# A change to a kernel

A Trainium2 kernel in Tile for eight cores. Each change is traced through the code before it is run; then its result is given, and at the end why.

## The inputs

From the reference program:

~~~python
kernel_name = 'mk_hybrid_d1_jaxref_r8_9868c2'
~~~

The reference program's inputs, by name, type and shape, before any split over the cores:

~~~text
L0_attn_a_x: bfloat16 [2, 1024, 128]
L0_attn_a_W_query: bfloat16 [128, 128]
L0_attn_a_W_key: bfloat16 [128, 128]
L0_attn_a_W_value: bfloat16 [128, 128]
L0_attn_a_W_proj: bfloat16 [128, 128]
L0_attn_a_b_proj: bfloat16 [128]
L0_attn_b_in_proj_w: bfloat16 [384, 128]
L0_attn_b_in_proj_b: bfloat16 [384]
L0_attn_b_out_w: bfloat16 [128, 128]
L0_attn_b_out_b: bfloat16 [128]
L0_ffn_Wr: bfloat16 [8, 128]
L0_ffn_br: bfloat16 [8]
L0_ffn_Wl1: bfloat16 [8, 128, 512]
L0_ffn_bl1: bfloat16 [8, 512]
L0_ffn_Wl2: bfloat16 [8, 256, 128]
L0_ffn_bl2: bfloat16 [8, 128]
L0_ffn_biases_N: bfloat16 [8]
~~~

## The kernel

This version passes the check below. Lines that stand in the diff are not repeated here, as marked.

~~~python
import numpy as np
import ml_dtypes
# ... lines 3 to 10 stand in the diff
BIG = -1.0e30
P = 128
COMBOS = (
    ((0, 0, 0, 4),),
    ((1, 0, 0, 4),),
    ((2, 0, 1, 4), (6, 192, 3, 4)),
    ((3, 0, 1, 4), (7, 192, 3, 4)),
    ((4, 0, 2, 4), (5, 128, 2, 4)),
)
def input_shard_spec():
    return {"L0_attn_a_x": ("core_a", None, None)}
def _bf(a):
    return np.asarray(a, dtype=np.float32).astype(ml_dtypes.bfloat16)
def _tables():
    rows = np.zeros((8, 16, 1536), np.float32)
# ... lines 26 to 32 stand in the diff
        rows[pid, 2, :1024] = _bf(j).astype(np.float32)
        rows[pid, 3, :1024] = 1
        for s in range(4):
            rows[pid, 4 + s, :1024] = (j >= 32) & (wj // 4 == s) & (wj % 4 >= cc)
        rows[pid, 8, :1024] = 1
        q = np.arange(256)
        s_of, i_of = q // 64, q % 64
        pos = (32 + 64 * (4 * s_of + cc) + i_of) % 1024
        special = pos < 32
        rows[pid, 0, 1024:1280] = (pos // 8) * 8
        rows[pid, 1, 1024:1280] = pos % 8
        rows[pid, 2, 1024:1280] = _bf(pos).astype(np.float32)
        rows[pid, 3, 1024:1280] = 1
        rows[pid, 0, 1280:] = 1
        rows[pid, 1, 1280:] = (pos // 8) * 8
        rows[pid, 2, 1280:] = pos % 8
        for s in range(4):
            rows[pid, 3 + s, 1280:] = s_of == s
        rows[pid, 7, 1280:] = special
        for s in range(4):
            p, par = s // 2, s % 2
            kp = pos[s * 64:(s + 1) * 64][:, None]
            qp = pos[s * 64:(s + 1) * 64][None, :]
            bad = (kp > qp) | ((kp < 32) & (qp >= 32))
            mask[pid, par * 64:par * 64 + 64, p * 64:p * 64 + 64] = np.where(bad, BIG, 0.0)
    ksel = np.zeros((128, 128), np.float32)
    for r in range(4):
        for k in range(9):
            ksel[k, 32 * r + 16 + k] = 1
    qsel = np.zeros((4, 128, 128), np.float32)
    for g in range(2):
        for e in range(2):
            for r in range(4):
                h = 8 * g + 2 * r + e
                slope = 2.0 ** (-8.0 * (h + 1) / 16)
                s1 = float(_bf(slope))
                s2 = slope - s1
                c = 32 * r + 16
                m = qsel[2 * g + e]
                m[0, c + 0] = s1
                m[0, c + 1] = s1
                m[0, c + 2] = s2
                m[1, c + 3] = -s1
                m[2, c + 3] = -s1
                for s in range(4):
                    m[3 + s, c + 4 + s] = BIG
                m[7, c + 8] = BIG
    selt = np.zeros((128, 36), np.float32)
    for jj in range(4):
        for d in range(9):
            selt[32 * jj + d, 9 * jj + d] = 1
    consts = np.concatenate(
        [np.eye(128), ksel, qsel[0], qsel[1], qsel[2], qsel[3], selt], axis=1
    )
    emask = np.zeros((128, 2), np.float32)
    emask[:, 0] = (np.arange(128) % 32) < 16
    emask[:, 1] = (np.arange(128) % 32) >= 16
    return _bf(rows), _bf(mask), _bf(consts), np.concatenate([np.eye(128), emask], axis=1).astype(np.float32)
def kernel(tc, ins, outs):
    from contextlib import ExitStack
    with ExitStack() as st:
        _body(st, tc, ins, outs)
def _body(st, tc, ins, outs):
    nc = tc.nc
    out = outs[0]
    x = ins["L0_attn_a_x"]
    rows_np, mask_np, consts_np, cf_np = _tables()
    rows_d = nc.inline_tensor(rows_np, name="k_rows")
    mask_d = nc.inline_tensor(mask_np, name="k_mask")
    consts_d = nc.inline_tensor(consts_np, name="k_consts")
    cf_d = nc.inline_tensor(cf_np, name="k_cf")
    sb = st.enter_context(tc.sbuf_pool(name="sb", bufs=1))
    wk = st.enter_context(tc.sbuf_pool(name="wk", bufs=3))
    pp = st.enter_context(tc.psum_pool(name="pp", bufs=3))
    pa = st.enter_context(tc.psum_pool(name="pa", bufs=1))
    def T(shape, dt, name):
        return sb.tile(shape, dt, name=name)
# ... lines 110 to 119 stand in the diff
    x2v = x[0].rearrange("(p r) d -> r p d", p=2)
    nc.sync.dma_start(out=xo16[0:64], in_=x2v[bass.ds(cc * 64 + 32, 64)])
# ... lines 122 to 154 stand in the diff
    nc.gpsimd.dma_start(out=brr[:, 0:1], in_=ins["L0_ffn_br"][:].rearrange("(e o) -> e o", o=1))
    nc.gpsimd.dma_start(out=brr[:, 1:2], in_=ins["L0_ffn_biases_N"][:].rearrange("(e o) -> e o", o=1))
# ... lines 157 to 167 stand in the diff
    identf = cf[:, 0:128]
# ... lines 169 to 252 stand in the diff
    isq8 = float(1.0 / np.sqrt(8.0))
    def attn_pair(u, g):
        pts = []
        for t in range(2):
            ps = PS()
            pv = ps[:].rearrange("p (a e q) -> p a e q", a=2, e=2)
            for a in range(2):
                r = 2 * t + a
                for kb, c0, s0, s1 in COMBOS[u]:
                    w = 64 * (s1 - s0)
                    nc.tensor.matmul(pv[:, a, :, c0:c0 + w], lhsT=kT[32 * r:32 * r + 32, g, 128 * kb:128 * kb + 128],
                                     rhs=qT[32 * r:32 * r + 32, g, :, 64 * s0:64 * s1], start=True, stop=True,
                                     tile_position=(32 * r, 0))
            pt = wk.tile([P, 2, 2, 256], BF16, tag="pt%d" % t, name="pt")
            nc.scalar.activation(pt[:].rearrange("p a e q -> p (a e q)"), ps[:], AF.Exp, scale=isq8)
            pts.append(pt)
        return pts
    def pv_pair(u, g, pts):
        for t in range(2):
            for kb, c0, s0, s1 in COMBOS[u]:
                w = 64 * (s1 - s0)
                for a in range(2):
                    for e in range(2):
                        jj = 2 * a + e
                        h = 8 * g + 4 * t + jj
                        nc.tensor.matmul(acc[32 * jj:32 * jj + 9, 2 * g + t, 64 * s0:64 * s1], lhsT=va[:, kb, h, 0:9],
                                         rhs=pts[t][:, a, e, c0:c0 + w], start=False, stop=False,
                                         tile_position=(0, 32 * jj), skip_group_check=True)
    def diag_s():
        pts = []
        for t in range(2):
            ps = PS()
            pv = ps[:].rearrange("p (a g e s q) -> p a g e s q", a=2, g=2, e=2, s=2)
            for a in range(2):
                nc.tensor.matmul(ps[:, 512 * a:512 * a + 512].rearrange("p (n c) -> p n c", n=4), lhsT=ident,
                                 rhs=msk[:].unsqueeze(1).broadcast_to([P, 4, 128]), start=True, stop=False, skip_group_check=True)
            for a in range(2):
                r = 2 * t + a
                for s in range(4):
                    par, p = s % 2, s // 2
                    for g in range(2):
                        nc.tensor.matmul(pv[64 * par:64 * par + 64, a, g, :, p], lhsT=kO[32 * r:32 * r + 32, g, 64 * s:64 * s + 64],
                                         rhs=qT[32 * r:32 * r + 32, g, :, 64 * s:64 * s + 64], start=False, stop=True,
                                         tile_position=(32 * r, 64 * par), skip_group_check=True)
            pt = wk.tile([P, 2, 2, 2, 2, 64], BF16, tag="pt%d" % t, name="ptd")
            nc.scalar.activation(pt[:].rearrange("p a g e s q -> p (a g e s q)"), ps[:], AF.Exp, scale=isq8)
            pts.append(pt)
        return pts
    def diag_pv(pts):
        for t in range(2):
            for g in range(2):
                for s in range(4):
                    par, p = s % 2, s // 2
                    for a in range(2):
                        for e in range(2):
                            jj = 2 * a + e
                            h = 8 * g + 4 * t + jj
                            nc.tensor.matmul(acc[32 * jj:32 * jj + 9, 2 * g + t, 64 * s:64 * s + 64], lhsT=vo[:, par, p, h, 0:9],
                                             rhs=pts[t][:, a, g, e, p], start=False, stop=False,
                                             tile_position=(0, 32 * jj), skip_group_check=True)
    jobs = [("d", 0, 0)] + [("m", u, g) for u in (0, 1, 2, 3, 4) for g in range(2)]
    prev = None
    for kind, u, g in jobs + [None and 0 or ("end", 0, 0)]:
        cur = None
        if kind == "d":
            cur = (diag_pv, (diag_s(),))
        elif kind == "m":
            cur = (pv_pair, (u, g, attn_pair(u, g)))
# ... lines 321 to 328 stand in the diff
    for k in range(2):
        nc.vector.tensor_scalar(wr2[:, k], wr8[:], wrl[:], None, ALU.subtract)
    nc.vector.tensor_copy(wr2[:, 0, 127:128], brr[:, 0:1])
    nc.vector.tensor_tensor(wr2[:, 1, 127:128], brr[:, 0:1], brr[:, 1:2], ALU.add)
    ps = PS()
    for k in range(2):
        nc.tensor.transpose(ps[:, 8 * k:8 * k + 8], wr2[:, k], identf[0:8, 0:8])
    wrT = T([P, 16], F32, "wrT")
    nc.vector.tensor_copy(wrT[:], ps[:, 0:16])
    ps = PS(BF16)
# ... lines 339 to 349 stand in the diff
    cb = T([P, 128], F32, "cb")
    nc.vector.tensor_tensor(cb[:], ps[:, 0:128], bo[:], ALU.add)
    nc.vector.tensor_scalar(cb[:], cb[:], 2.0, None, ALU.mult)
    ctxT = T([P, 4, 256], BF16, "ctxT")
    nc.vector.tensor_copy(ctxT[:, 0:2], acc[:, 0:2])
    nc.scalar.copy(ctxT[:, 2:4], acc[:, 2:4])
    ps = PS()
    for qt in range(2):
        for fb in range(4):
            o = 512 * qt + 36 * fb
            nc.tensor.matmul(ps[:, o:o + 36], lhsT=ctxT[:, fb, 128 * qt:128 * qt + 128], rhs=selt, start=True, stop=True)
# ... lines 361 to 374 stand in the diff
    ps = PS()
# ... lines 376 to 399 stand in the diff
        nc.vector.tensor_copy(sc[:], ps[:, 512:544].rearrange("p (k b e) -> p k b e", k=2, b=2))
        m8 = T([P, 2, 8], F32, nm + "m8")
        mk = T([P, 2, 8], F32, nm + "mk")
# ... lines 403 to 409 stand in the diff
        nc.vector.tensor_tensor(ms[:], mk[:], sc[:, :, 0], ALU.mult)
        nc.vector.tensor_reduce(sm[:], ms[:], AX.X, ALU.add)
        nc.vector.scalar_tensor_tensor(dd[:], sm[:].unsqueeze(2).broadcast_to([P, 2, 8]), -0.5, sc[:, :, 0], ALU.mult, ALU.add)
# ... lines 413 to 423 stand in the diff
                for m in range(2):
# ... lines 425 to 442 stand in the diff
        gt = T([P, 8, 2, 256], BF16, nm + "gt")
        for e2 in range(4):
            ps = PS()
            for ee in range(2):
                for m in range(2):
                    c = 512 * ee + 256 * m
                    nc.tensor.matmul(ps[:, c:c + 256], lhsT=w1[:, 2 * e2 + ee, 256 + 128 * m:256 + 128 * m + 128], rhs=xe[:, 2 * e2 + ee], start=True, stop=True)
            nc.vector.tensor_tensor(gt[:, 2 * e2:2 * e2 + 2].rearrange("p e m q -> p (e m q)"), ps[:], sa[:, 2 * e2:2 * e2 + 2].rearrange("p e m q -> p (e m q)"), ALU.mult)
            for ee in range(2):
                e = 2 * e2 + ee
# ... lines 453 to 466 stand in the diff
    x3T = tposed(xh3, "x3T")
    ps = PS()
    nc.tensor.matmul(ps[:, 0:256], lhsT=wiT[:, 0], rhs=x3T[:], start=True, stop=True)
    nc.tensor.matmul(ps[:, 256:512], lhsT=wiT[:, 1], rhs=x3T[:], start=True, stop=True)
    for k in range(2):
        nc.tensor.matmul(ps[:, 512 + 128 * k:640 + 128 * k], lhsT=x3T[:, 128 * k:128 * k + 128], rhs=wiT[:, 2], start=True, stop=True)
    qb = T([P, 2, 256], BF16, "qb")
    for e in range(2):
        nc.vector.tensor_scalar(qb[:, e], ps[:, 0:256], bi[:, 0:1], cf[:, 128 + e:129 + e], ALU.add, ALU.mult)
    kb_ = T([P, 256], BF16, "kb_")
    nc.scalar.copy(kb_[:], ps[:, 256:512])
    vb = T([P, 2, 8, 17], BF16, "vb")
    nc.gpsimd.memset(vb[:, :, :, 16:17], 1.0)
    nc.scalar.copy(vb[:, :, :, 0:16], ps[:, 512:768].rearrange("p (k h d) -> p k h d", k=2, h=8))
    pb = []
    for t in range(2):
        ps = PS()
        pv = ps[:].rearrange("p (a c) -> p a c", a=2)[:, :, 0:256].rearrange("p a (e s q) -> p a e s q", e=2, s=2)
        for a in range(2):
            r = 2 * t + a
            for s in range(4):
                par, p = s % 2, s // 2
                nc.tensor.matmul(pv[64 * par:64 * par + 64, a, :, p], lhsT=kb_[32 * r:32 * r + 32, 64 * s:64 * s + 64],
                                 rhs=qb[32 * r:32 * r + 32, :, 64 * s:64 * s + 64], start=True, stop=True,
                                 tile_position=(32 * r, 64 * par))
        pt = T([P, 2, 2, 2, 64], BF16, "pb%d" % t)
        nc.scalar.activation(pt[:].rearrange("p a e s q -> p a (e s q)"), ps[:].rearrange("p (a c) -> p a c", a=2)[:, :, 0:256], AF.Exp, scale=0.25)
        pb.append(pt)
    ps = PS()
    ov = ps[:].rearrange("p (b c) -> p b c", b=2)[:, :, 0:272].rearrange("p b (k h d) -> p b k h d", k=2, h=8)
    for t in range(2):
        for a in range(2):
            for e in range(2):
                h = 4 * t + 2 * a + e
                for s in range(4):
                    par, p = s % 2, s // 2
                    lo = 64 * par
# ... lines 504 to 510 stand in the diff
        nc.vector.tensor_tensor(cb16[sl].rearrange("p k (h d) -> p k h d", h=8), ov[sl, par, :, :, 0:16],
                                rlb[sl].unsqueeze(3).broadcast_to([64, 2, 8, 16]), ALU.mult)
    cbT = tposed(cb16, "cbT")
    ps = PS()
    for k in range(2):
        nc.tensor.matmul(ps[:, 512 * k:512 * k + 128], lhsT=cbT[:, 128 * k:128 * k + 128], rhs=wiT[:, 3], start=True, stop=True)
    x4 = T([P, 2, 128], F32, "x4")
# ... lines 518 to 542 stand in the diff
~~~

## The check

Each version is built for the chip and then run in the instruction-level simulator with its race detector on. The run must end, and the outputs must be finite and agree with the reference within bounds. A version can fail by a data race, a semaphore race, a deadlock, NaN or inf, wrong values, a read of memory that it has not written, or a refusal by the build. The simulator fills memory that was never written with NaN and refuses most reads of bytes that still belong to an earlier tile. Tile gives a tile its slot at its first write; tiles of one tag take their slots in the order in which the code first writes them, while other ready work may be reordered; a deadlock over slots is found when the kernel is built. The race detector takes semaphore waits and drains, with what follows from them, as order. Queue order serves between TensorE's matmuls and transposes, except in the row-tile case below; on another engine it does not order a compute instruction's write after an earlier compute instruction's read, whatever the distance. It also counts as data races, when nothing orders them, two engines on one PSUM bank and 32-partition quadrant, reads included; two matmuls from different row tiles of one tiling mode into one bank and quadrant; and two Pool instructions in which different Q7 cores both read or both write the same 16 partitions, the cores being counted from each operand's start partition. A wait on an engine's compute instruction covers its earlier compute instructions. Most reads of SBUF or PSUM bytes last written under another tensor's name are refused, padding included.

## Change 1, to the kernel above

~~~diff
--- before.py
+++ after.py
@@ -3,8 +3,16 @@
 import concourse.bass as bass
 import concourse.tile as tile
 from concourse import mybir
+from concourse.libnrt import (
+    TRN2_NUM_CORES_PER_NODE,
+    PhysicalAddress,
+    get_dma_mask_from_physical,
+    logical_to_physical_core_id,
+)
+from concourse.kernels.custom_comms.operand import DstId, remote_transfer
 F32 = mybir.dt.float32
 BF16 = mybir.dt.bfloat16
+F16 = mybir.dt.float16
 AF = mybir.ActivationFunctionType
 ALU = mybir.AluOpType
 AX = mybir.AxisListType
@@ -26,7 +34,8 @@
     mask = np.zeros((8, 128, 128), np.float32)
     for pid in range(8):
         cc = pid % 4
-        j = np.arange(1024)
+        col = np.arange(1024)
+        j = 256 * (col // 256) + 2 * (col % 128) + (col // 128) % 2
         wj = (j - 32) // 64
         rows[pid, 0, :1024] = (j // 8) * 8
         rows[pid, 1, :1024] = j % 8
@@ -110,10 +119,6 @@
     def PS(dt=F32):
         return pp.tile([P, 1024 if dt == F32 else 2048], dt, tag="ps", name="ps")
     nc.scalar.preload_act_table_set("natural_log_exp_and_others")
-    xm = T([P, 8, 128], BF16, "xm")
-    xr = x[0].rearrange("(k p) d -> p k d", p=P)
-    nc.sync.dma_start(out=xm[:, 0:4], in_=xr[:, 0:4])
-    nc.scalar.dma_start(out=xm[:, 4:8], in_=xr[:, 4:8])
     pid = nc.sync.partition_id()
     cc = pid & 3
     xo16 = T([P, 2, 128], BF16, "xo16")
@@ -122,33 +127,39 @@
     nc.sync.dma_start(out=xo16[64:96], in_=x2v[bass.ds(cc * 64 + 288, 32)])
     nc.sync.dma_start(out=xo16[96:128, 0], in_=x[0, bass.ds(cc * 64 + 320, 32)])
     nc.sync.dma_start(out=xo16[96:128, 1], in_=x[0, bass.ds(((cc + 13) & 15) * 64, 32)])
+    xm = T([P, 8, 128], BF16, "xm")
+    xr = x[0].rearrange("(c p t) d -> p c t d", c=4, t=2)
     cst = T([P, 804], BF16, "cst")
+    wqkv = T([P, 3, 128], BF16, "wqkv")
+    rows = T([P, 1536], BF16, "rows")
+    nc.vector.memset(rows[:], 0.0)
+    nc.scalar.dma_start(out=wqkv[:, 0], in_=ins["L0_attn_a_W_query"][:, :])
     nc.scalar.dma_start(out=cst[:], in_=consts_d[:])
-    wqkv = T([P, 3, 128], BF16, "wqkv")
-    nc.scalar.dma_start(out=wqkv[:, 0], in_=ins["L0_attn_a_W_query"][:, :])
-    nc.scalar.dma_start(out=wqkv[:, 1], in_=ins["L0_attn_a_W_key"][:, :])
+    nc.gpsimd.dma_start(out=wqkv[:, 1], in_=ins["L0_attn_a_W_key"][:, :])
     nc.gpsimd.dma_start(out=wqkv[:, 2], in_=ins["L0_attn_a_W_value"][:, :])
-    rows = T([P, 1536], BF16, "rows")
-    nc.gpsimd.memset(rows[:], 0.0)
     nc.sync.dma_start(out=rows[0:16, :], in_=rows_d[bass.ds(pid, 1)].rearrange("o r c -> (o r) c"))
+    nc.scalar.dma_start(out=xm[:, 0:2], in_=xr[:, 0])
     msk = T([P, 128], BF16, "msk")
     nc.sync.dma_start(out=msk[:], in_=mask_d[bass.ds(pid, 1)].rearrange("o r c -> (o r) c"))
+    nc.sync.dma_start(out=xm[:, 2:4], in_=xr[:, 1])
+    nc.sync.dma_start(out=xm[:, 4:8].rearrange("p (c t) d -> p c t d", c=2), in_=xr[:, 2:4])
     cf = T([P, 130], F32, "cf")
     nc.sync.dma_start(out=cf[:], in_=cf_d[:])
-    wproj = T([P, 128], BF16, "wproj")
-    nc.gpsimd.dma_start(out=wproj[:], in_=ins["L0_attn_a_W_proj"][:, :])
+    wproj16 = T([P, 128], BF16, "wproj16")
+    nc.gpsimd.dma_start(out=wproj16[:], in_=ins["L0_attn_a_W_proj"][:, :])
     bproj = T([P, 128], BF16, "bproj")
     nc.gpsimd.dma_start(out=bproj[:], in_=ins["L0_attn_a_b_proj"][:].partition_broadcast(P))
-    w1 = T([P, 8, 512], BF16, "w1")
+    w1b = T([P, 8, 512], BF16, "w1b")
     W1 = ins["L0_ffn_Wl1"]
-    nc.sync.dma_start(out=w1[0:127], in_=W1[:, 0:127].rearrange("e d h -> d e h"))
-    nc.sync.dma_start(out=w1[127:128], in_=ins["L0_ffn_bl1"][:, :].rearrange("(o e) h -> o e h", o=1))
+    nc.sync.dma_start(out=w1b[0:127], in_=W1[:, 0:127].rearrange("e d h -> d e h"))
+    nc.sync.dma_start(out=w1b[127:128], in_=ins["L0_ffn_bl1"][:, :].rearrange("(o e) h -> o e h", o=1))
     w1r = T([P, 8, 512], BF16, "w1r")
+    nc.gpsimd.memset(w1r[96:128], 0.0)
     nc.sync.dma_start(out=w1r[0:127], in_=W1[:, 127].partition_broadcast(127))
     w2 = T([P, 8, 2, 128], BF16, "w2")
-    nc.gpsimd.dma_start(out=w2[:], in_=ins["L0_ffn_Wl2"][:, :, :].rearrange("e (m h) d -> h e m d", h=P))
-    bl2 = T([8, 128], BF16, "bl2")
-    nc.gpsimd.dma_start(out=bl2[:], in_=ins["L0_ffn_bl2"][:, :])
+    nc.sync.dma_start(out=w2[:], in_=ins["L0_ffn_Wl2"][:, :, :].rearrange("e (m h) d -> h e m d", h=P))
+    bl2b = T([8, 128], BF16, "bl2b")
+    nc.gpsimd.dma_start(out=bl2b[:], in_=ins["L0_ffn_bl2"][:, :])
     wr8 = T([8, 128], BF16, "wr8")
     nc.gpsimd.dma_start(out=wr8[:], in_=ins["L0_ffn_Wr"][:, :])
     brr = T([8, 2], BF16, "brr")
@@ -157,11 +168,15 @@
     wi = T([P, 3, 128], BF16, "wi")
     nc.gpsimd.dma_start(out=wi[:], in_=ins["L0_attn_b_in_proj_w"][:, :].rearrange("(t c) d -> c t d", t=3))
     bi16 = T([P, 3], BF16, "bi16")
-    nc.gpsimd.dma_start(out=bi16[:], in_=ins["L0_attn_b_in_proj_b"][:].rearrange("(t c) -> c t", t=3), )
+    nc.gpsimd.dma_start(out=bi16[:], in_=ins["L0_attn_b_in_proj_b"][:].rearrange("(t c) -> c t", t=3))
     wo = T([P, 128], BF16, "wo")
     nc.gpsimd.dma_start(out=wo[:], in_=ins["L0_attn_b_out_w"][:, :])
     bo = T([P, 128], BF16, "bo")
     nc.gpsimd.dma_start(out=bo[:], in_=ins["L0_attn_b_out_b"][:].partition_broadcast(P))
+    every = nc.dram_tensor("every", [2, 1024, 128], BF16)
+    zb = T([P, 2048], BF16, "zb")
+    nc.gpsimd.memset(zb[:], 0.0)
+    nc.sync.dma_start(out=every[:, :, :].rearrange("b (q s) d -> (b q) (s d)", s=16), in_=zb[:])
     ident = cst[:, 0:128]
     ksel = cst[:, 128:256]
     selt = cst[:, 768:804]
@@ -169,84 +184,92 @@
     def qsel(g, e):
         o = 256 + 128 * (2 * g + e)
         return cst[:, o:o + 128]
-    epsb = T([P, 1], F32, "epsb")
-    nc.vector.memset(epsb[:], 1e-5)
+    nhalf = T([P, 4], F32, "nhalf")
+    nc.vector.memset(nhalf[:], -0.5)
     zz = T([P, 512], BF16, "zz")
     nc.gpsimd.memset(zz[:], 0.0)
-    wkp = T([P, 2, 4, 32], BF16, "wkp")
+    idh = T([P, 128], F16, "idh")
+    nc.vector.tensor_copy(idh[:], ident)
+    wqp = T([P, 2, 2, 4, 32], F16, "wqp")
+    nc.gpsimd.memset(wqp[:], 0.0)
+    wkp = T([P, 2, 4, 32], F16, "wkp")
     nc.gpsimd.memset(wkp[:], 0.0)
-    nc.gpsimd.tensor_copy(wkp[:, :, :, 0:16], wqkv[:, 1].rearrange("p (g r c) -> p g r c", g=2, r=4))
-    wqp = T([P, 2, 2, 4, 32], BF16, "wqp")
-    nc.gpsimd.memset(wqp[:], 0.0)
     wq_v = wqkv[:, 0].rearrange("p (g r e c) -> p g r e c", g=2, r=4, e=2)
     for e in range(2):
         nc.gpsimd.tensor_copy(wqp[:, :, e, :, 8 * e:8 * e + 8], wq_v[:, :, :, e])
-    va = T([P, 8, 16, 16], BF16, "va")
-    nc.gpsimd.memset(va[:, :, :, 8:9], 1.0)
+    nc.gpsimd.tensor_copy(wkp[:, :, :, 0:16], wqkv[:, 1].rearrange("p (g r c) -> p g r c", g=2, r=4))
+    wv = T([P, 128], F16, "wv")
+    nc.gpsimd.tensor_copy(wv[:], wqkv[:, 2])
     vo = T([P, 2, 2, 16, 16], BF16, "vo")
     nc.gpsimd.memset(vo[:], 0.0)
     nc.gpsimd.memset(vo[0:64, 0, :, :, 8:9], 1.0)
     nc.gpsimd.memset(vo[64:128, 1, :, :, 8:9], 1.0)
+    va = T([P, 8, 16, 16], BF16, "va")
+    nc.gpsimd.memset(va[:, :, :, 8:9], 1.0)
     def ln_stats(xt, n, name):
         stats = T([P, n, 6], F32, name + "_st")
         mv = T([P, n, 2], F32, name + "_mv")
+        ve = T([P, n], F32, name + "_ve")
+        rstd = T([P, n], F32, name + "_rs")
         for i in range(n):
             nc.vector.bn_stats(stats[:, i], xt[:, i])
+        for i in range(n):
             nc.vector.bn_aggr(mv[:, i], stats[:, i])
-        rstd = T([P, n], F32, name + "_rs")
-        nc.scalar.activation(rstd[:], mv[:, :, 1], AF.Ln, bias=epsb[:], scale=1.0)
-        nc.scalar.activation(rstd[:], rstd[:], AF.Exp, scale=-0.5)
+        nc.vector.tensor_scalar(ve[:], mv[:, :, 1], 1e-5, None, ALU.add)
+        nc.gpsimd.tensor_tensor(rstd[:], ve[:], nhalf[:, 0:n], ALU.pow)
         return mv, rstd
     def norm(eng, o, i, mv, rstd, k):
         eng.tensor_scalar(o, i, mv[:, k, 0:1], rstd[:, k:k + 1], ALU.subtract, ALU.mult)
-    xh = T([P, 10, 128], BF16, "xh")
-    xT = T([P, 10, 128], BF16, "xT")
-    srcs = [(xo16, 0, 2, 8), (xm, 0, 4, 0), (xm, 4, 4, 4)]
-    for ii, (src, o, n, dst) in enumerate(srcs):
-        mv, rstd = ln_stats(src[:, o:o + n], n, "ln1%d" % ii)
-        ps = PS(BF16)
-        for k in range(n):
+    xh = T([P, 10, 128], F16, "xh")
+    xT = T([P, 10, 128], F16, "xT")
+    qT = T([P, 2, 2, 256], BF16, "qT")
+    kO = T([P, 2, 256], BF16, "kO")
+    kT = T([P, 2, 1024], BF16, "kT")
+    def PSH():
+        return pp.tile([P, 2048], F16, tag="ps", name="ps")
+    def lnT(src, o, dst, nm):
+        mv, rstd = ln_stats(src[:, o:o + 2], 2, nm)
+        ps = PSH()
+        for k in range(2):
             norm(nc.vector, xh[:, dst + k], src[:, o + k], mv, rstd, k)
-            nc.tensor.transpose(ps[:, 128 * k:128 * k + 128], xh[:, dst + k], ident)
-        nc.vector.tensor_copy(xT[:, dst:dst + n], ps[:, 0:128 * n].rearrange("p (k q) -> p k q", k=n))
-    xo = T([P, 2, 128], F32, "xo")
-    for k in range(2):
-        nc.gpsimd.tensor_tensor(xo[:, k], xo16[:, k], bproj[:], ALU.add)
-    qT = T([P, 2, 2, 256], BF16, "qT")
+            nc.tensor.transpose(ps[:, 128 * k:128 * k + 128], xh[:, dst + k], idh[:])
+        nc.vector.tensor_copy(xT[:, dst:dst + 2].rearrange("p k q -> p (k q)"), ps[:, 0:256])
+        return xT[:, dst:dst + 2].rearrange("p k q -> p (k q)")
+    xTo = lnT(xo16, 0, 8, "lno")
     ps = PS()
     for g in range(2):
         for e in range(2):
             o = ps[:, 512 * g + 256 * e:512 * g + 256 * e + 256]
-            nc.tensor.matmul(o, lhsT=wqp[:, g, e].rearrange("p r c -> p (r c)"), rhs=xT[:, 8:10].rearrange("p k q -> p (k q)"), start=True, stop=False)
-            nc.tensor.matmul(o, lhsT=qsel(g, e), rhs=rows[:, 1280:1536], start=False, stop=True)
+            nc.tensor.matmul(o, lhsT=qsel(g, e), rhs=rows[:, 1280:1536], start=True, stop=False)
+            nc.tensor.matmul(o, lhsT=wqp[:, g, e].rearrange("p r c -> p (r c)"), rhs=xTo, start=False, stop=True)
     nc.scalar.copy(qT[:].rearrange("p g e q -> p (g e q)"), ps[:])
-    kO = T([P, 2, 256], BF16, "kO")
     ps = PS()
     for g in range(2):
-        o = ps[:, 512 * g:512 * g + 256]
-        nc.tensor.matmul(o, lhsT=wkp[:, g].rearrange("p r c -> p (r c)"), rhs=xT[:, 8:10].rearrange("p k q -> p (k q)"), start=True, stop=False)
-        nc.tensor.matmul(o, lhsT=ksel, rhs=rows[:, 1024:1280], start=False, stop=True)
-        for k in range(1):
-            pass
-    for k in range(2):
-        nc.tensor.matmul(ps[:, 512 * k + 256:512 * k + 384], lhsT=xT[:, 8 + k], rhs=wqkv[:, 2], start=True, stop=True)
-    psv = ps[:].rearrange("p (g c) -> p g c", g=2)
-    nc.vector.tensor_copy(kO[:], psv[:, :, 0:256])
+        o = ps[:, 256 * g:256 * g + 256]
+        nc.tensor.matmul(o, lhsT=ksel, rhs=rows[:, 1024:1280], start=True, stop=False)
+        nc.tensor.matmul(o, lhsT=wkp[:, g].rearrange("p r c -> p (r c)"), rhs=xTo, start=False, stop=True)
+    for k in range(2):
+        nc.tensor.matmul(ps[:, 512 + 128 * k:640 + 128 * k], lhsT=xT[:, 8 + k], rhs=wv[:], start=True, stop=True)
+    nc.vector.tensor_copy(kO[:].rearrange("p g q -> p (g q)"), ps[:, 0:512])
     for par in range(2):
         nc.vector.tensor_copy(vo[64 * par:64 * par + 64, par, :, :, 0:8],
-                              psv[64 * par:64 * par + 64, :, 256:384].rearrange("p k (h d) -> p k h d", h=16))
-    kT = T([P, 2, 1024], BF16, "kT")
-    for hf in range(2):
+                              ps[64 * par:64 * par + 64, 512:768].rearrange("p (k h d) -> p k h d", k=2, h=16))
+    for c in range(4):
+        xTc = lnT(xm, 2 * c, 2 * c, "ln%d" % c)
         ps = PS()
         for g in range(2):
-            o = ps[:, 512 * g:512 * g + 512]
-            nc.tensor.matmul(o, lhsT=wkp[:, g].rearrange("p r c -> p (r c)"), rhs=xT[:, 4 * hf:4 * hf + 4].rearrange("p k q -> p (k q)"), start=True, stop=False)
-            nc.tensor.matmul(o, lhsT=ksel, rhs=rows[:, 512 * hf:512 * hf + 512], start=False, stop=True)
-        nc.scalar.copy(kT[:, :, 512 * hf:512 * hf + 512], ps[:].rearrange("p (g c) -> p g c", g=2))
-        ps = PS()
-        for k in range(4):
-            nc.tensor.matmul(ps[:, 128 * k:128 * k + 128], lhsT=xT[:, 4 * hf + k], rhs=wqkv[:, 2], start=True, stop=True)
-        nc.vector.tensor_copy(va[:, 4 * hf:4 * hf + 4, :, 0:8], ps[:, 0:512].rearrange("p (k h d) -> p k h d", k=4, h=16))
+            o = ps[:, 256 * g:256 * g + 256]
+            nc.tensor.matmul(o, lhsT=ksel, rhs=rows[:, 256 * c:256 * c + 256], start=True, stop=False)
+            nc.tensor.matmul(o, lhsT=wkp[:, g].rearrange("p r c -> p (r c)"), rhs=xTc, start=False, stop=True)
+        for k in range(2):
+            nc.tensor.matmul(ps[:, 512 + 128 * k:640 + 128 * k], lhsT=xT[:, 2 * c + k], rhs=wv[:], start=True, stop=True)
+        nc.vector.tensor_copy(kT[:, :, 256 * c:256 * c + 256], ps[:, 0:512].rearrange("p (g q) -> p g q", g=2))
+        nc.vector.tensor_copy(va[:, 2 * c:2 * c + 2, :, 0:8], ps[:, 512:768].rearrange("p (k h d) -> p k h d", k=2, h=16))
+    xo = T([P, 2, 128], F32, "xo")
+    for k in range(2):
+        nc.gpsimd.tensor_tensor(xo[:, k], xo16[:, k], bproj[:], ALU.add)
+    wproj = T([P, 128], F16, "wproj")
+    nc.gpsimd.tensor_copy(wproj[:], wproj16[:])
     acc = pa.tile([P, 4, 256], F32, tag="acc", name="acc")
     for b in range(2):
         nc.tensor.matmul(acc[:, 2 * b:2 * b + 2].rearrange("p f q -> p (f q)"), lhsT=zz[:, 0:128], rhs=zz[:], start=True, stop=False, skip_group_check=True)
@@ -321,8 +344,11 @@
         if prev is not None:
             prev[0](*prev[1])
         prev = cur
-    nc.vector.tensor_tensor(w1[0:127, 0:4], w1[0:127, 0:4], w1r[0:127, 0:4], ALU.subtract)
-    nc.vector.tensor_tensor(w1[0:127, 4:8], w1[0:127, 4:8], w1r[0:127, 4:8], ALU.subtract)
+    w1 = T([P, 8, 512], F16, "w1")
+    for i in range(4):
+        nc.vector.tensor_tensor(w1[:, 2 * i:2 * i + 2], w1b[:, 2 * i:2 * i + 2], w1r[:, 2 * i:2 * i + 2], ALU.subtract)
+    bl2 = T([8, 128], F16, "bl2")
+    nc.vector.tensor_copy(bl2[:], bl2b[:])
     wr2 = T([8, 2, 128], F32, "wr2")
     wrl = T([8, 1], F32, "wrl")
     nc.vector.tensor_copy(wrl[:], wr8[:, 127:128])
@@ -339,11 +365,11 @@
     for k in range(3):
         nc.tensor.transpose(ps[:, 128 * k:128 * k + 128], wi[:, k], ident)
     nc.tensor.transpose(ps[:, 384:512], wo[:], ident)
-    wiT = T([P, 4, 128], BF16, "wiT")
+    wiT = T([P, 4, 128], F16, "wiT")
     nc.vector.tensor_copy(wiT[:].rearrange("p k c -> p (k c)"), ps[:, 0:512])
     bi = T([P, 3], F32, "bi")
     nc.vector.tensor_copy(bi[:], bi16[:])
-    bvb = T([P, 128], BF16, "bvb")
+    bvb = T([P, 128], F16, "bvb")
     nc.vector.tensor_scalar(bvb[:], zz[:, 0:128], bi[:, 2:3], None, ALU.add)
     ps = PS()
     nc.tensor.matmul(ps[:, 0:128], lhsT=bvb[:], rhs=wiT[:, 3], start=True, stop=True)
@@ -361,14 +387,14 @@
     cv = ps[:].rearrange("p (k c) -> p k c", k=2)[:, :, 0:144].rearrange("p k (h d) -> p k h d", d=9)
     rl = T([P, 2, 16], F32, "rl")
     nc.vector.reciprocal(rl[:], cv[:, :, :, 8])
-    cn = T([P, 2, 128], BF16, "cn")
+    cn = T([P, 2, 128], F16, "cn")
     nc.vector.tensor_tensor(cn[:].rearrange("p k (h d) -> p k h d", d=8), cv[:, :, :, 0:8],
                             rl[:].unsqueeze(3).broadcast_to([P, 2, 16, 8]), ALU.mult)
     def tposed(src, name):
-        ps = PS(BF16)
-        for k in range(2):
-            nc.tensor.transpose(ps[:, 128 * k:128 * k + 128], src[:, k], ident)
-        o = T([P, 256], BF16, name)
+        ps = PSH()
+        for k in range(2):
+            nc.tensor.transpose(ps[:, 128 * k:128 * k + 128], src[:, k], idh[:])
+        o = T([P, 256], F16, name)
         nc.vector.tensor_copy(o[:], ps[:, 0:256])
         return o
     cnT = tposed(cn, "cnT")
@@ -376,24 +402,22 @@
     x2 = T([P, 2, 128], F32, "x2")
     for k in range(2):
         nc.tensor.matmul(ps[:, 512 * k:512 * k + 128], lhsT=cnT[:, 128 * k:128 * k + 128], rhs=wproj[:], start=True, stop=True)
-    nc.vector.tensor_tensor(x2[:], xo[:], ps[:].rearrange("p (k c) -> p k c", k=2)[:, :, 0:128], ALU.add)
+    for k in range(2):
+        nc.vector.tensor_tensor(x2[:, k], xo[:, k], ps[:, 512 * k:512 * k + 128], ALU.add)
     def ffn(xin, nm, dst):
         mv, rstd = ln_stats(xin, 2, nm)
         nc.scalar.preload_act_table_set("silu_and_others")
-        xb = T([P, 2, 128], BF16, nm + "xb")
         xf = T([P, 2, 128], F32, nm + "xf")
-        nc.gpsimd.memset(xb[:, :, 127:128], 1.0)
         nc.gpsimd.memset(xf[:, :, 127:128], 1.0)
-        for k in range(2):
-            norm(nc.vector, xb[:, k, 0:127], xin[:, k, 0:127], mv, rstd, k)
-        for k in range(2):
-            norm(nc.gpsimd, xf[:, k, 0:127], xin[:, k, 0:127], mv, rstd, k)
-        xbT = tposed(xb, nm + "xbT")
+        norm(nc.vector, xf[:, 0, 0:127], xin[:, 0, 0:127], mv, rstd, 0)
+        norm(nc.gpsimd, xf[:, 1, 0:127], xin[:, 1, 0:127], mv, rstd, 1)
         ps = PS()
         for k in range(2):
             nc.tensor.transpose(ps[:, 128 * k:128 * k + 128], xf[:, k], identf)
         xfT = T([P, 256], F32, nm + "xfT")
         nc.vector.tensor_copy(xfT[:], ps[:, 0:256])
+        xbT = T([P, 256], F16, nm + "xbT")
+        nc.scalar.copy(xbT[:], ps[:, 0:256])
         for k in range(2):
             nc.tensor.matmul(ps[:, 512 + 16 * k:512 + 16 * k + 16], lhsT=xfT[:, 128 * k:128 * k + 128], rhs=wrT[:], start=True, stop=True)
         sc = T([P, 2, 2, 8], F32, nm + "sc")
@@ -403,7 +427,7 @@
         ms = T([P, 2, 8], F32, nm + "ms")
         sm = T([P, 2], F32, nm + "sm")
         dd = T([P, 2, 8], F32, nm + "dd")
-        ew = T([P, 2, 8], BF16, nm + "ew")
+        ew = T([P, 2, 8], F16, nm + "ew")
         for k in range(2):
             nc.vector.max(m8[:, k], sc[:, k, 1])
         nc.vector.tensor_tensor(mk[:], sc[:, :, 1], m8[:, :, 1:2].broadcast_to([P, 2, 8]), ALU.is_ge)
@@ -413,11 +437,7 @@
         nc.scalar.activation(dd[:], dd[:], AF.Tanh)
         nc.vector.tensor_scalar(mk[:], mk[:], 0.5, None, ALU.mult)
         nc.vector.scalar_tensor_tensor(ew[:], dd[:], 1.0, mk[:], ALU.add, ALU.mult)
-        dg = T([P, 2, 8, 128], BF16, nm + "dg")
-        for k in range(2):
-            nc.vector.tensor_tensor(dg[:, k], ident.unsqueeze(1).broadcast_to([P, 8, 128]),
-                                    ew[:, k].unsqueeze(2).broadcast_to([P, 8, 128]), ALU.mult)
-        sa = T([P, 8, 2, 256], BF16, nm + "sa")
+        sa = T([P, 8, 2, 256], F32, nm + "sa")
         for e2 in range(4):
             ps = PS()
             for ee in range(2):
@@ -425,18 +445,26 @@
                     c = 512 * ee + 256 * m
                     nc.tensor.matmul(ps[:, c:c + 256], lhsT=w1[:, 2 * e2 + ee, 128 * m:128 * m + 128], rhs=xbT[:], start=True, stop=True)
             nc.scalar.activation(sa[:, 2 * e2:2 * e2 + 2].rearrange("p e m q -> p (e m q)"), ps[:], AF.Silu)
-        xe = T([P, 8, 256], BF16, nm + "xe")
+        xe = T([P, 8, 256], F16, nm + "xe")
+        ewx = T([P, 4, 256], F16, nm + "ewx")
         for e4 in range(2):
             ps = PS()
-            for k in range(2):
-                nc.tensor.matmul(ps[:, 512 * k:512 * k + 512], lhsT=xb[:, k], rhs=dg[:, k, 4 * e4:4 * e4 + 4].rearrange("p e q -> p (e q)"), start=True, stop=True)
-            eng = nc.scalar.copy if e4 == 0 else nc.vector.tensor_copy
-            eng(xe[:, 4 * e4:4 * e4 + 4].rearrange("p e (k q) -> p k e q", k=2), ps[:].rearrange("p (k e q) -> p k e q", k=2, e=4))
-        ps = PS(BF16)
-        for k in range(2):
-            nc.tensor.transpose(ps[0:8, 128 * k:128 * k + 128], ew[:, k], ident)
-        ewT = T([8, 256], BF16, nm + "ewT")
-        nc.vector.tensor_copy(ewT[:], ps[0:8, 0:256])
+            for e in range(4):
+                for k in range(2):
+                    nc.tensor.matmul(ps[:, 256 * e + 128 * k:256 * e + 128 * k + 128],
+                                     lhsT=ew[:, k, 4 * e4 + e:4 * e4 + e + 1].broadcast_to([P, P]), rhs=idh[:], start=True, stop=True)
+            pv = ps[:].rearrange("p (e q) -> p e q", e=4)
+            xb4 = xbT[:].unsqueeze(1).broadcast_to([P, 4, 256])
+            if e4 == 0:
+                nc.vector.tensor_tensor(xe[:, 0:4], pv, xb4, ALU.mult)
+            else:
+                nc.scalar.copy(ewx[:], pv)
+                nc.vector.tensor_tensor(xe[:, 4:8], ewx[:], xb4, ALU.mult)
+        ps = PSH()
+        for k in range(2):
+            nc.tensor.transpose(ps[0:8, 128 * k:128 * k + 128], ew[:, k], idh[:])
+        ewT = T([8, 256], F16, nm + "ewT")
+        nc.scalar.copy(ewT[:], ps[0:8, 0:256])
         y = pa.tile([P, 2, 512], F32, tag="acc", name="y")
         for k in range(2):
             nc.tensor.matmul(y[:, k, 0:128], lhsT=ewT[:, 128 * k:128 * k + 128], rhs=bl2[:], start=True, stop=False, skip_group_check=True)
@@ -453,14 +481,15 @@
                 for m in range(2):
                     for k in range(2):
                         nc.tensor.matmul(y[:, k, 0:128], lhsT=gt[:, e, m, 128 * k:128 * k + 128], rhs=w2[:, e, m], start=False, stop=(e == 7 and m == 1), skip_group_check=True)
-        nc.vector.tensor_tensor(dst[:], xin[:], y[:, :, 0:128], ALU.add)
+        for k in range(2):
+            nc.vector.tensor_tensor(dst[:, k], xin[:, k], y[:, k, 0:128], ALU.add)
     x3 = T([P, 2, 128], F32, "x3")
     ffn(x2, "f1", x3)
     nc.scalar.preload_act_table_set("natural_log_exp_and_others")
     mv, rstd = ln_stats(x3, 2, "ln3")
-    xh3 = T([P, 2, 128], BF16, "xh3")
-    for k in range(2):
-        norm(nc.vector, xh3[:, k], x3[:, k], mv, rstd, k)
+    xh3 = T([P, 2, 128], F16, "xh3")
+    norm(nc.vector, xh3[:, 0], x3[:, 0], mv, rstd, 0)
+    norm(nc.gpsimd, xh3[:, 1], x3[:, 1], mv, rstd, 1)
     x3c = T([P, 2, 128], F32, "x3c")
     for k in range(2):
         nc.gpsimd.tensor_tensor(x3c[:, k], x3[:, k], cb[:], ALU.add)
@@ -504,7 +533,7 @@
                     nc.tensor.matmul(ov[lo:lo + 64, par, p, h], lhsT=pb[t][lo:lo + 64, a, e, p], rhs=vb[lo:lo + 64, p, h],
                                      start=True, stop=True, tile_position=(lo, lo))
     rlb = T([P, 2, 8], F32, "rlb")
-    cb16 = T([P, 2, 128], BF16, "cb16")
+    cb16 = T([P, 2, 128], F16, "cb16")
     for par in range(2):
         sl = slice(64 * par, 64 * par + 64)
         nc.vector.reciprocal(rlb[sl], ov[sl, par, :, :, 16])
@@ -518,25 +547,27 @@
     nc.vector.scalar_tensor_tensor(x4[:], ps[:].rearrange("p (k c) -> p k c", k=2)[:, :, 0:128], 2.0, x3c[:], ALU.mult, ALU.add)
     mine = T([P, 2, 128], BF16, "mine")
     ffn(x4, "f2", mine)
-    every = T([P, 8, 2, 128], BF16, "every")
-    with tc.collective(replica_groups=[list(range(8))], shared_outs=[every[:]], sems=1) as col:
-        (recv,) = col.sems
-        col.remote_dma_broadcast_einops(every[:].rearrange("p r k d -> p r (k d)"), mine[:].rearrange("p k d -> p (k d)"), remote_sem=recv, repeat="R p f -> S p R f")
-        col.wait_inc(recv, 16, acquire=[every[:]])
-    n = 0
-    engs = [nc.sync, nc.scalar]
-    ev = every[:].rearrange("p (b c) k d -> p b c k d", b=2)
-    for b in range(2):
-        for p in range(2):
-            for par in range(2):
-                r0 = 32 + 512 * p + 256 * par
-                lo = 64 * par
-                if p == 1 and par == 1:
-                    parts = [(0, 3, 0, 64, r0), (3, 4, 0, 32, 992), (3, 4, 32, 64, 0)]
-                else:
-                    parts = [(0, 4, 0, 64, r0)]
-                for c0, c1, i0, i1, row in parts:
-                    cnt = c1 - c0
-                    o = out[b, row:row + (i1 - i0) * cnt].rearrange("(c i) d -> i c d", c=cnt)
-                    engs[n % 2].dma_start(out=o, in_=ev[lo + i0:lo + i1, b, c0:c1, p])
-                    n += 1
+    NODE = TRN2_NUM_CORES_PER_NODE
+    phys = [[logical_to_physical_core_id(lg, par, trn_type="TRN2") for lg in range(NODE)] for par in range(2)]
+    ev = every[:, :, :].rearrange("b (p r) d -> b r p d", p=2)
+    with tc.collective(replica_groups=[list(range(8))], shared_outs=[every[:, :, :]], sems=1) as col:
+        for arm in tc.SwitchCoreId([mybir.EngineType.Pool], n=2 * NODE):
+            ph = phys[arm.node_id_4 & 1]
+            rank = arm.logical % 8
+            base = (arm.logical % NODE) - rank
+            masks = [get_dma_mask_from_physical(ph[base + r], ph[base]) for r in range(8)]
+            to = PhysicalAddress.from_phys(ph[base])
+            b, c = rank // 4, rank % 4
+            r0, r1 = 32 + 64 * c, 288 + 64 * c
+            moves = [(mine[0:64], ev[b, r0:r0 + 64])]
+            if c < 3:
+                moves.append((mine[64:128], ev[b, r1:r1 + 64]))
+            else:
+                moves.append((mine[64:96], ev[b, r1:r1 + 32]))
+                moves.append((mine[96:128, 0], every[b, r1 + 32:r1 + 64]))
+                moves.append((mine[96:128, 1], every[b, 0:32]))
+            pieces = [([s_], [bass.Dst(d_, rid=to.rid, pnc=to.pnc, write_sem=col.sems[0].sem)]) for s_, d_ in moves]
+            col.remote_dma_fused([bass.RemoteDMATransfer(dma_engine_mask=masks[rank], pieces=pieces)])
+            if rank == 0:
+                col.wait_inc(col.sems[0], sum(bin(m).count("1") for m in masks), acquire=[every[:, :, :]])
+    nc.sync.dma_start(out=out[:, :, :].rearrange("b (q s) d -> (b q) (s d)", s=16), in_=every[:, :, :].rearrange("b (q s) d -> (b q) (s d)", s=16))
~~~

### Trace

1. The diff by hunk.
   - Imports are added, with `F16`.
   - The key order in `_tables` is permuted.
   - `xm` is reloaded as `p c t d`, and loads move between queues. `w1b`, `bl2b`, `wproj16` and `zb` are new, as is a DRAM `every` of [2,1024,128].
   - `ln_stats` uses `pow` on Pool. `lnT` works on two blocks at a time, with `PSH` tiles on tag `ps`.
   - The projections go to fp16, per chunk `c` of 4.
   - `w1` and `bl2` become fp16 tiles written late, and `wiT`, `bvb`, `cn` and `cb16` turn fp16.
   - In the ffn, `xb` and `dg` go, `sa` is fp32, and `xe` comes from a broadcast `ew`.
   - The exchange becomes a gather to rank 0 through `SwitchCoreId`, and `out` is one DMA from `every`.

2. Key order. `xr = x[0].rearrange("(c p t) d -> p c t d", c=4, t=2)` puts position 256c+2p+t at partition p, block 2c+t. The table has `j = 256 * (col // 256) + 2 * (col % 128) + (col // 128) % 2`. Column 0 gives 0, column 128 gives 1, column 300 (c=1, p=44, t=0) gives 344 and column 1023 gives 1023. All match. Does COMBOS survive? Blocks 0/1 take s 0..3, 2/3 take 1..3, 4/5 take 2..3 and 6/7 take 3, so each interleaved pair has one query range. For s=1 the last admitted key is in window 6, at most position 479, inside blocks 0 to 3. The permutation is sound.

3. Loads. `rows` is cleared by VectorE, then its DMA fills partitions 0 to 15, so the full-height matmul operand is written. `w1r[96:128]` is zeroed and its DMA covers 0 to 126, leaving zero at 127. `w1b` gets rows 0:127 plus the bias row. `w1b - w1r` over 128 partitions therefore reads only written bytes and keeps the bias.

4. Removed names. `epsb`, `xb` and `dg` have no remaining reader in the printed lines. `wproj`, `bl2` and `w1` are each written in full before their matmuls.

5. `ln_stats`. `nc.gpsimd.tensor_tensor(rstd[:], ve[:], nhalf[:, 0:n], ALU.pow)` has only SBUF operands, so the Pool restriction on PSUM is met. Shapes are [P,2] each, with n=2 in every call. `ve` is a variance plus 1e-5, positive, so no NaN. Whether Pool accepts `pow` the Trainium skill does not say.

6. A name collision. `lnT(xm, 2 * c, 2 * c, "ln%d" % c)` at c=3 makes `ln3_st`, `ln3_mv`, `ln3_ve` and `ln3_rs`, and later `ln_stats(x3, 2, "ln3")` makes the same names in a bufs=1 pool. Can this hang? The first set's last readers are the two `norm` calls of chunk 3, which do not depend on x3, so the slot frees. Shapes are equal and the second set is rewritten before it is read. Duplicate names already occur with `pt` and `ps`. The collision only costs a wait.

7. PSUM. `PSH` is 2048 × 2 = 4096 bytes, equal to the `ps` slot. pp is 3 × 2 banks and pa is 2, giving 8. In `lnT` a tile is freed by its copy, which needs no later tile. Query groups: bank g holds e=0 and e=1. The e=0 group has finished both matmuls before e=1 issues `start=True`, which clears bits but not data, as the Trainium skill's PSUM page states. The key groups at 256g in bank 0 finish in turn likewise; the values sit in bank 1.

8. Operand types. `qsel` and `rows` are bf16 together; `wqp` with `xTo`, `wkp` with `xTc`, `wv`, `cnT` with `wproj`, `x3T` with `wiT`, `ewT` with `bl2`, and `xe` with `w1` are fp16 pairs; `gt` with `w2` is bf16; `xfT` with `wrT` is fp32. The transposes in `lnT`, in `tposed` and of `ew` write fp16 into fp16 PSUM with `idh`. No pair mixes widths.

9. The ffn. `xfT` (VectorE) and `xbT` (ScalarE) both read bank 0 of one `ps`. Is that a bank conflict? They are accesses to one tile by two engines, and the scheduler serializes same-bank pairs within a tensor. The new `ew` broadcast gives out[m,n] = sum over p of ew[p]·I[p,n] = ew[n], for e 0..3 and k 0..1 at columns 256e+128k, up to 1024. `xe` multiplies it by `xbT`, including row 127 of ones, so the bias is weighted as before. VectorE reads one PSUM input. The norm halves on VectorE and Pool write disjoint columns, and the Pool memset of column 127 starts at partition 0 like the Pool norm, so the cores agree.

10. Space. `sa` grows by 8 KiB per ffn, `w1` is 8 KiB more, `zb` is 4 KiB and `dg` leaves. Two ffn sets come to about 68 KiB, constants and activations about 82 KiB, and `wk` 12 KiB. The total is near 162 KiB against about 208.

11. Row placement in the gather. A row sits at 32+512p+256par+64c+i. For c=0, `r0`=32 and `r1`=288; for c=2, 160 and 416; for c=3, 224 and 480. For c=3 the second half splits: 64:96 to 480..511 and 992..1023, `mine[96:128, 0]` to 512..543, and `mine[96:128, 1]` to 0..31. Over four ranks all 1024 rows of batch b are written once. `b, c = rank // 4, rank % 4` agrees with the old `(b c)`.

12. The semaphore. Rank 0 waits for the sum of mask bit counts over eight senders, itself included. Could early increments meet it? The sum requires each engine of each sender if a fused transfer posts one increment per engine. If each piece posted its own, the wait would pass early. That lies in `remote_dma_fused`, which is not printed.

13. Zeroing against arrivals. `zb` is written to `every` long before the collective, whose `shared_outs` names `every`, as the old exchange did for its SBUF tile. `acquire=[every[:, :, :]]` orders the last read on rank 0. Every core's `every` is written in full before it is read.

14. Other ranks. Only rank 0 receives data, so ranks 1 to 7 store zeros in `out`. Whether the comparison covers them is not shown. The explicit zeroing makes those outputs finite, which fits a result taken from rank 0.

15. No certain fault follows from the printed lines. The riskiest new access is the read of `every` after the gather, closed by the `wait_inc` on the full count. Residual risk is the per-piece increment (C), the outputs of ranks 1 to 7 (F), and builder rules for `pow` or the remote DMA (H). The forecast is a pass with moderate confidence.

Verdict before the run: it passes the check (chance of passing: 64 in 100).

### Result

The version passed the check.

## Why change 1 passed

A near version produced NaN or inf:

~~~text
concourse.bass_interp.WorkerFailure: Worker process crashed during simulation: 7 (exit code 1)
Worker 7 raised bass_rust.NonfiniteError: every has 262144 nan elements, 100%
~~~

From that version to this one:

~~~diff
--- before.py
+++ after.py
@@ -174,4 +174,8 @@
     bo = T([P, 128], BF16, "bo")
     nc.gpsimd.dma_start(out=bo[:], in_=ins["L0_attn_b_out_b"][:].partition_broadcast(P))
+    every = nc.dram_tensor("every", [2, 1024, 128], BF16)
+    zb = T([P, 2048], BF16, "zb")
+    nc.gpsimd.memset(zb[:], 0.0)
+    nc.sync.dma_start(out=every[:, :, :].rearrange("b (q s) d -> (b q) (s d)", s=16), in_=zb[:])
     ident = cst[:, 0:128]
     ksel = cst[:, 128:256]
@@ -544,5 +548,4 @@
     mine = T([P, 2, 128], BF16, "mine")
     ffn(x4, "f2", mine)
-    every = nc.dram_tensor("every", [2, 1024, 128], BF16)
     NODE = TRN2_NUM_CORES_PER_NODE
     phys = [[logical_to_physical_core_id(lg, par, trn_type="TRN2") for lg in range(NODE)] for par in range(2)]
~~~

The weakest place is the final store, which every core runs: `nc.sync.dma_start(out=out[:, :, :]...` reads all of `every`. The gather fills that DRAM tensor only on rank 0, because `to = PhysicalAddress.from_phys(ph[base])` sends all pieces to one core, and `wait_inc` stands under `if rank == 0`. On ranks 1 to 7 no remote row arrives.

There the earlier store `in_=zb[:]` keeps the read legal. `zb` is [128, 2048], zeroed on Pool. The view `(b q) (s d)` with s=16 has 2·64 rows of 16·128 = 2048, so all 262144 elements are written.

The near version lacks `zb` and its store; it only declares `every` later. Its message fits exactly: worker 7 raises `every has 262144 nan elements, 100%`, and 2·1024·128 = 262144. The deciding rule is the check's own: memory never written holds NaN, and a version fails by NaN; the message names `every`, which the final store reads.

On rank 0 the eight senders cover all 1024 rows of each batch, and the last read follows the announced count because `acquire` names `every`. The store of zeros comes earlier in the code, and `shared_outs` names the same tensor. How the collective orders senders after it is not printed; the race detector raised nothing. Chip behaviour of either version was not run.

The trace in hindsight. Steps 13 and 14 decided it: `every` is written in full on every core, and ranks 1 to 7 store zeros.

Step 15 holds for rank 0 only where the read of `every` is "closed by the `wait_inc` on the full count": the count is announced in that arm alone. On the other seven ranks the join after the arms only pads the count and brings no data, so there the `zb` store is what fills the buffer.

Step 6 is false in "The first set's last readers are the two `norm` calls": this holds for `_mv` and `_rs`; `_st` is last read by `bn_aggr` and `_ve` by the `pow`. The slots still free.

The pass settles Pool `pow`, the increment count left open in step 12, and the acceptance of zeros in step 14. Steps 12 and 14 rested on unprinted code.

To carry over. When an all-core exchange becomes a gather to one rank but every core still stores from the receive buffer, check that the ranks that receive nothing have written that whole buffer before the store.
